# A change to a kernel

A Trainium2 kernel in raw Bass. Each change is traced through the code before it is run; then its result is given, and at the end why.

## The inputs

From the reference program:

~~~python
kernel_name = 'mk_conv_preact_d4_conv_nchw2048_r4_3a6150'
~~~

The reference program's inputs, by name, type and shape:

~~~text
x: float32 [4, 512, 16, 16]
L0_conv_w1: float32 [64, 512]
L0_conv_b1: float32 [64]
L0_conv_w2: float32 [64, 512]
L0_conv_b2: float32 [64]
L0_conv_w3: float32 [512, 512]
L0_conv_b3: float32 [512]
L0_conv_alpha: float32 [1]
L1_conv_conv_w: float32 [512, 512, 1, 9]
L1_conv_conv_b: float32 [512]
L1_conv_prelu_a: float32 []
L2_conv_w1: float32 [64, 512]
L2_conv_b1: float32 [64]
L2_conv_w2: float32 [64, 512]
L2_conv_b2: float32 [64]
L2_conv_w3: float32 [512, 512]
L2_conv_b3: float32 [512]
L2_conv_alpha: float32 [1]
L3_conv_W: float32 [512, 512, 9, 1]
L3_conv_b: float32 [512]
~~~

## The kernel

This version passes the check below. Parts that the changes do not touch are left out, as marked.

~~~python
from contextlib import ExitStack
import concourse.bass as bass
from concourse import mybir
from concourse.alu_op_type import AluOpType as ALU
F32 = mybir.dt.float32
BF16 = mybir.dt.bfloat16
ACT = mybir.ActivationFunctionType
AX_X = mybir.AxisListType.X
P = 128
N = 4
C = 512
K = C // P
T = 16
POS = T * T
PC = POS // P
D = C // 8
G = 32
CG = C // G
COLS = N * T
NC = N * K
# ... lines 21 to 29 stand in the diff
ORDER = [(0, 0), (0, 1), (0, 2), (1, 0), (1, 1), (2, 0), (2, 1), (3, 0), (3, 1),
         (1, 2), (2, 2), (3, 2), (0, 3), (1, 3), (2, 3), (3, 3)]
class NormSems:
    def __init__(self, sem, l):
        self.stats = sem(f"stats_ready{l}")
        if l == 2:
            self.halves = sem("half_stats_ready")
# ... lines 37 to 43 left out
        self.rstd = sem(f"rstd_ready{l}")
        self.neg = sem(f"mean_negated{l}")
        self.done = sem(f"norm_ready{l}")
class AttentionSems:
# ... lines 48 to 55 stand in the diff
        self.r_ready = sem(f"r_ready{l}")
        self.s_mm = sem(f"s_mm{l}")
# ... lines 58 to 61 left out
        self.pt_copied = sem(f"pt_copied{l}")
        self.o_mm = sem(f"o_mm{l}")
# ... lines 64 to 71 stand in the diff
    def __init__(self, sem, l):
        units = range(K)
        self.scaled = sem(f"first_state_scaled{l}")
        self.bias = sem(f"input_bias{l}")
        self.inb = sem(f"inputs_ready{l}")
        self.early = sem(f"first_inputs_ready{l}")
        self.y = [sem(f"products_done{l}_{u}") for u in units]
        if l == 1:
            self.sloped = [sem(f"sloped_branch_ready_{u}") for u in units]
            self.summed = [sem(f"first_products_summed_{u}") for u in units]
# ... lines 82 to 84 left out
        self.state = [sem(f"state_ready{l}_{u}") for u in units]
        self.taken = sem(f"state_taken{l}")
        self.last_in = sem(f"last_input{l}")
        self.result = sem(f"last_strip_done{l}")
def preact_stack(nc, a):
    with ExitStack() as ctx:
        def sb(name, shape, dt=F32):
            return ctx.enter_context(nc.sbuf_tensor(name, shape, dt))
        def sem(name):
            return ctx.enter_context(nc.semaphore(name))
        banks = ctx.enter_context(nc.psum_tensor("banks", [P, 8, 512], F32))
        bank = [banks[:, b] for b in range(8)]
        scores = banks.rearrange("p b c -> p (b c)")[:, 512 - POS:512 + POS]
        x0 = sb("x0", [P, N, K, POS])
        xT = sb("xT", [P, N, PC, C])
        par = sb("par", [P, NPAR])
        ident = sb("ident", [P, P])
        gavg = sb("gavg", [P, P])
        gavg4 = sb("gavg4", [P, P])
        centre = sb("centre", [P, 2, P])
# ... lines 105 to 111 stand in the diff
        dev = sb("dev", [P, NC, SETS])
        dev2 = sb("dev2", [P, NC, SETS])
# ... lines 114 to 122 left out
        rstd = sb("rstd", [P, NC])
        gneg = sb("gneg", [P, NC])
        nmr = sb("nmr", [P, NC])
# ... lines 126 to 132 stand in the diff
        probT = sb("probT", [P, PC, POS])
        mx = sb("mx", [P, PC])
        nmx = sb("nmx", [P, PC])
        rsum = sb("rsum", [P, PC])
        rrec = sb("rrec", [P, PC])
        rel = sb("rel", [P, K, POS])
        rx = sb("rx", [P, K, POS])
        shift = sb("shift", [P, NC])
        shifted = sb("shifted", [P, K, POS])
        state = sb("state", [P, 2, K, COLS])
        inb = sb("inb", [P, T, K, COLS])
        sloped = sb("sloped", [P, K, COLS])
        share = sb("share", [P, 2, K, COLS])
        rest = sb("rest", [P, K, COLS])
        negb = sb("negb", [P, K])
        bmr = sb("bmr", [P, NC])
        oma = sb("oma", [P, 1])
        sign = sb("sign", [P, 1])
        signal = sb("signal", [P, 2])
        signb = sb("signb", [P, K])
        bent = sb("bent", [P, K])
        s_half = [sem(f"first_image_loaded{h}") for h in range(2)]
        s_x = [None] + [sem(f"x_loaded{n}") for n in range(1, N)]
        s_xT = [sem(f"xT_loaded{n}") for n in range(N)]
        s_shift = sem("shift_ready")
# ... lines 158 to 166 left out
        s_zeros = sem("zeros_set")
        s_out = sem("out_stored")
        norm = [NormSems(sem, l) for l in range(4)]
# ... lines 170 to 186 stand in the diff
        by_vector = {0: 3, 2: 2}
        def centred(l, r):
# ... lines 189 to 191 left out
        def images(engine, image):
            image(0, 0, first=True)
            with engine.Fori(0, (N - 2) // 2) as pair:
# ... lines 195 to 200 stand in the diff
        @block.sync
        def _(sp):
            sp.dma_start(x0[:, 0, 0:K // 2], a["x"][:, 0, 0:K // 2]).then_inc(s_half[0], 16)
            sp.dma_start(centre[:], a["centre"]).then_inc(s_gavg, 16)
            sp.dma_start(gavg[:], a["gavg"]).then_inc(s_gavg, 16)
            sp.dma_start(par[:], a["par"]).then_inc(s_small, 16)
            sp.dma_start(ident[:], a["ident"]).then_inc(s_small, 16)
            sp.dma_start(w3[0][:], a["w3_0"]).then_inc(s_w3[0], 16)
            for n in range(1, N):
                sp.dma_start(x0[:, n], a["x"][:, n]).then_inc(s_x[n], 16)
# ... lines 211 to 220 left out
            for p in range(2):
                sp.wait_ge(scan[3].result, (p + 1) * K // 2)
                ks = slice(p * K // 2, (p + 1) * K // 2)
# ... lines 224 to 226 left out
        def _(pe):
            def keep_warm(count, b):
                for _ in range(count):
                    nc.tensor.matmul(bank[b], zeros[:, 0:P], zeros[:], start=True, stop=True)
            def group_means(l, r):
                s = norm[l]
                c0, c1 = norm_rounds(l)[r]
                if in_halves(l, r):
                    pe.wait_ge(s.halves, 2 * K)
                    pe.wait_ge(s_gavg4, 1)
                    nc.tensor.matmul(bank[4][:, 0:K * 2 * SETS], gavg4[:], st4[:, :, :, 1],
                                     start=True, stop=True).then_inc(s.mean, 1)
                    return
                pe.wait_ge(s.stats, c1 if l != 2 else c1 - K)
                nc.tensor.matmul(bank[4][:, 0:(c1 - c0) * SETS], gavg[:], st[:, c0:c1, :, 1],
                                 start=True, stop=True).then_inc(s.mean, 1)
            def group_variances(l, r):
                s = norm[l]
                c0, c1 = norm_rounds(l)[r]
                pe.wait_ge(s.vadd, r + 1)
                if in_halves(l, r):
                    nc.tensor.matmul(bank[5][:, 0:K * 2 * SETS], gavg4[:], vadd4[:], start=True, stop=True)\
                        .then_inc(s.var, 1)
                    return
                nc.tensor.matmul(bank[5][:, 0:(c1 - c0) * SETS], gavg[:], vadd[:, c0:c1],
                                 start=True, stop=True).then_inc(s.var, 1)
            def set_deviations(l, r):
                s = norm[l]
                c0, c1 = norm_rounds(l)[r]
# ... lines 256 to 261 left out
            def summed_variances(l, r):
                s = norm[l]
                c0, c1 = norm_rounds(l)[r]
# ... lines 265 to 269 left out
            def attention(l):
# ... lines 271 to 275 left out
                def relu_branch(xn_s, m, done, ks=range(K)):
                    for k in ks:
                        mm = nc.tensor.matmul(bank[2 + m // 2][:, m % 2 * POS:(m % 2 + 1) * POS],
                                              w3[l][:, k, m * P:(m + 1) * P], xn_s[:, k],
                                              start=(k == 0), stop=(k == K - 1))
                    if done:
                        mm.then_inc(s.a_mm, 1)
                if l == 0:
                    pe.wait_ge(s_small, 32)
                def image(n, h, first=False, last=False):
                    for k in range(K):
                        pe.wait_ge(s.xn_ready, n * K + k + 1)
                        mm = nc.tensor.matmul(bank[1][:, 0:POS], w12[l][:, k], xn[h][:, k],
# ... lines 289 to 307 stand in the diff
                    for ic in range(PC):
                        rows = slice(ic * D, (ic + 1) * D)
# ... lines 310 to 325 stand in the diff
                        for ic in range(PC):
# ... lines 327 to 352 stand in the diff
                for j, (k, m) in enumerate(ORDER):
                    first = all(o[1] != m for o in ORDER[:j])
# ... lines 355 to 357 left out
                    if k not in seen:
                        pe.wait_ge(s.state[k], q + 1)
                        seen.add(k)
                    for c in range(0, P, TILE):
                        mm = nc.tensor.matmul(
# ... lines 363 to 366 left out
            def clear_banks():
                pe.wait_ge(norm[1].gvar, 2)
                for b in range(K, 2 * K):
                    mm = nc.tensor.matmul(bank[b][:, 0:COLS], zeros[:, 0:P], zeros[:, 0:COLS],
                                          start=True, stop=True, skip_group_check=True)
                mm.then_inc(scan[1].cleared, 1)
# ... lines 373 to 379 left out
            def relu_scan():
                pe.wait_ge(s_wc[3], 16)
                with pe.Fori(0, T - 1) as i:
# ... lines 383 to 388 stand in the diff
                    group_means(l, r)
                    keep_warm(WARM_MEANS[l], WARM_BANK[l])
                    summed_variances(l, r)
                else:
                    group_means(l, r)
                    keep_warm(WARM_MEANS[l], WARM_BANK[l])
# ... lines 395 to 407 left out
        def _(act):
            act.dma_start(x0[:, 0, K // 2:], a["x"][:, 0, K // 2:]).then_inc(s_half[1], 16)
            act.dma_start(w12[0][:], a["w12_0"]).then_inc(s_w12[0], 16)
            def attention(l, b12, b3):
                s = att[l]
                def image(n, h, first=False, last=False):
                    act.wait_ge(s.e_mm, n + 1)
                    for rows in (slice(0, D), slice(D, 2 * D)):
                        nc.scalar.activation(e1[rows], bank[1][0:D, 0:POS], ACT.Relu,
# ... lines 417 to 425 stand in the diff
                                             bias=nmx[:, ic:ic + 1], accum_out=rsum[:, ic:ic + 1])\
                            .then_inc(s.exp_done, 1)
                    def normalise_next():
                        act.wait_ge(norm[l].done, 2)
                        for k in range(K):
                            src, dst = image_in(l, n + 1)[:, k], xn[1 - h][:, k]
                            if l == 2:
                                dst = dst.rearrange("p (t j) -> p t j", t=T)
                            c = (n + 1) * K + k
                            nc.scalar.activation(dst, src, ACT.Identity, bias=nmr[:, bass.ds(c, 1)],
                                                 scale=rstd[:, bass.ds(c, 1)]).then_inc(s.xn_ready, 1)
                    for m in range(K):
                        if m == 0:
                            act.wait_ge(s.a_mm, n * 2 + 1)
                        if m == 2:
                            act.wait_ge(s.pt_mm, n * PC + 1)
                            nc.scalar.copy(by_rows(l, probT[:, 0]), in_order(l, bank[1][:, 0:POS])).then_inc(s.pt_copied, 1)
                            if not last and not first:
                                normalise_next()
                            act.wait_ge(s.a_mm, n * 2 + 2)
                        nc.scalar.activation(rel[:, m], bank[2 + m // 2][:, m % 2 * POS:(m % 2 + 1) * POS],
                                             ACT.Relu, bias=par[:, b3 + m:b3 + m + 1]).then_inc(s.r_ready, 1)
# ... lines 448 to 461 stand in the diff
                s = scan[1]
                if isinstance(q, int) and q == 1:
                    act.wait_ge(s.cleared, 1)
                elif not (isinstance(q, int) and q == 0):
                    for k in range(K):
                        act.wait_ge(s.state[k], q)
                if not (isinstance(q, int) and q == 0):
                    nc.scalar.copy(banks[:, K * h:K * h + K, 0:COLS], inb[:, t]).then_inc(s.seeded, 1)
                nc.scalar.activation(share[:, h], inb[:, t], ACT.Identity, scale=oma[:, 0:1]).then_inc(s.share, 1)
# ... lines 471 to 482 stand in the diff
                        step_inputs(i * 2 + EARLY - 1 + h, i * 2 + EARLY + h, h)
                step_inputs(T - 2, T - 1, 0)
                act.wait_ge(s.taken, T - 1)
                step_inputs(T - 1, T - 2, 1)
                with act.Fori(0, (T - 4) // 2) as i:
                    last = i * -2 + (T - 3)
                    for h in range(2):
                        step_inputs(i * 2 + T + h, last + -h, h)
                step_inputs(2 * T - 4, 1, 0)
                act.wait_ge(s.last_in, 1)
                step_inputs(2 * T - 3, 0, 1)
            act.wait_ge(s_zeros, 1)
            nc.scalar.activation(warm[:], zeros[:, 0:1], ACT.Exp)
# ... lines 496 to 503 stand in the diff
            def link(ins):
                chain[0] += 1
                ins.then_inc(s_dve, 1)
                dve.wait_ge(s_dve, chain[0])
            def column_stats(l, n, k, src):
                nc.vector.bn_stats(st[:, n * K + k].rearrange("p a b -> p (a b)"), src).then_inc(norm[l].stats, 1)
# ... lines 510 to 525 stand in the diff
                nc.vector.tensor_scalar(svar4[:], st4[:, :, :, 2], 2 * SETS / POS, EPS, ALU.mult, ALU.add)\
                    .then_inc(s_dve, 1)
                chain[0] += 1
                dve.wait_ge(s.mean, r + 1)
                link(nc.vector.reduce_sum(gmean[:, 0:K], bank[4][:, 0:K * 2 * SETS]
# ... lines 531 to 534 left out
                nc.vector.tensor_tensor(vadd4[:], svar4[:], dev42[:], ALU.add).then_inc(s.vadd, 1)
                nc.vector.tensor_scalar(gneg[:, 0:K], gmean[:, 0:K], -1.0, None, ALU.mult).then_inc(s.neg, 1)
            def set_variances(l, r):
                s = norm[l]
                c0, c1 = norm_rounds(l)[r]
                if in_halves(l, r):
                    half_variances(l, r)
                    return
                dve.wait_ge(s.stats, c1 if l != 2 else c1 - K)
                if centred(l, r):
                    nc.vector.tensor_scalar(svar[:, c0:c1], st[:, c0:c1, :, 2], SETS / POS, EPS, ALU.mult, ALU.add)\
                        .then_inc(s.svar, 1)
                    deviations = bank[7][:, 0:(c1 - c0) * SETS].rearrange("p (c s) -> p c s", s=SETS)
                    dve.wait_ge(s.dev, 1)
                    link(nc.vector.tensor_copy(dev[:, c0:c1], deviations))
                    nc.vector.tensor_tensor(dev2[:, c0:c1], dev[:, c0:c1], dev[:, c0:c1], ALU.mult).then_inc(s.vadd, 1)
                    dve.wait_ge(s.mean, r + 1)
                    link(nc.vector.reduce_sum(gmean[:, c0:c1], bank[4][:, 0:(c1 - c0) * SETS]
                                              .rearrange("p (c s) -> p c s", s=SETS), AX_X))
                    nc.vector.tensor_scalar(gneg[:, c0:c1], gmean[:, c0:c1], -1.0, None, ALU.mult).then_inc(s.neg, 1)
                    return
                nc.vector.tensor_scalar(svar[:, c0:c1], st[:, c0:c1, :, 2], SETS / POS, EPS, ALU.mult, ALU.add)\
                    .then_inc(s_dve, 1)
                chain[0] += 1
                dve.wait_ge(s.mean, r + 1)
                link(nc.vector.reduce_sum(gmean[:, c0:c1], bank[4][:, 0:(c1 - c0) * SETS]
                                          .rearrange("p (c s) -> p c s", s=SETS), AX_X))
                link(nc.vector.tensor_tensor(dev[:, c0:c1], st[:, c0:c1, :, 1],
                                             gmean[:, c0:c1].unsqueeze(2).to_broadcast([P, c1 - c0, SETS]),
                                             ALU.subtract))
                link(nc.vector.tensor_tensor(dev2[:, c0:c1], dev[:, c0:c1], dev[:, c0:c1], ALU.mult))
                nc.vector.tensor_tensor(vadd[:, c0:c1], svar[:, c0:c1], dev2[:, c0:c1], ALU.add).then_inc(s.vadd, 1)
                nc.vector.tensor_scalar(gneg[:, c0:c1], gmean[:, c0:c1], -1.0, None, ALU.mult).then_inc(s.neg, 1)
            def variances(l, r):
                s = norm[l]
                c0, c1 = norm_rounds(l)[r]
# ... lines 571 to 577 left out
            def normalise_first(l):
                for k in range(K):
                    dve.wait_ge(norm[l].rstd, k * 2 // K + 1)
                    dst = xn[0][:, k]
                    if l == 2:
                        dst = dst.rearrange("p (t j) -> p t j", t=T)
                    nc.vector.tensor_scalar(dst, image_in(l, 0)[:, k], gmean[:, k:k + 1], rstd[:, k:k + 1],
                                            ALU.subtract, ALU.mult).then_inc(att[l].xn_ready, 1)
# ... lines 586 to 605 stand in the diff
                    dve.wait_ge(s.exp_done, (n + 1) * PC)
                    nc.vector.reciprocal(rrec[:], rsum[:]).then_inc(s.chain, 1)
                    dve.wait_ge(s.chain, n * 2 + 2)
                    for ic in range(PC):
# ... lines 610 to 631 stand in the diff
                    nc.vector.tensor_copy(by_rows(l, probT[:, 1]), in_order(l, bank[0][:, 0:POS])).then_inc(s.pt_copied, 1)
                    for m in range(2, by_vector[l] if last else K):
                        add_residual(m)
                    for m in range(K):
                        dve.wait_ge(s.o_mm, n * K + m + 1)
                        if last and m >= by_vector[l]:
                            dve.wait_ge(s.rx_pool, m - by_vector[l] + 1)
# ... lines 639 to 666 stand in the diff
                place = slice((N - 1) * T, COLS)
                for ks in (range(K // 2), range(K // 2, K)):
# ... lines 669 to 680 stand in the diff
                nc.vector.tensor_tensor(inb[:, 1:EARLY, :, place], inb[:, 1:EARLY, :, place],
                                        cb.unsqueeze(1).unsqueeze(3).to_broadcast([P, EARLY - 1, K, T]), ALU.add)\
                    .then_inc(s.early, 1)
                def product(k, h):
# ... lines 685 to 696 stand in the diff
                def prelu_sum(q, t, h, k):
                    dve.wait_ge(s.y[k], q + 1)
                    nc.vector.tensor_tensor(rest[:, k], product(k, h), inb[:, t, k], ALU.add).then_inc(s.summed[k], 1)
                def prelu_sloped(q, t, h, k):
                    if isinstance(q, int) and q == 0:
                        dve.wait_ge(s.summed[k], 1)
                    else:
                        dve.wait_ge(s.y[k], q + 1)
                    nc.vector.scalar_tensor_tensor(sloped[:, k], summed(q, k, h), par[:, PA_1:PA_1 + 1],
# ... lines 706 to 713 stand in the diff
                        relu_state(q, t, h, k)
# ... lines 715 to 746 left out
                with dve.Fori(0, (T - 4) // 2) as i:
                    last = i * -2 + (T - 3)
# ... lines 749 to 763 left out
            def signed_constants():
                dve.wait_ge(s_dve, chain[0])
                nc.vector.tensor_scalar(signb[:], par[:, CB_1:CB_1 + K], sign[:, 0:1], None, ALU.mult).then_inc(s_dve, 1)
                chain[0] += 1
                for i, al in enumerate((AL_0, AL_2)):
                    nc.vector.tensor_scalar(signal[:, i:i + 1], par[:, al:al + 1], sign[:, 0:1], None, ALU.mult)\
                        .then_inc(s_dve, 1)
                    chain[0] += 1
                dve.wait_ge(s_dve, chain[0])
# ... lines 773 to 784 stand in the diff
                        half_stats(0, (k,))
                set_variances(l, 0)
                if l == 0:
                    signs()
                variances(l, 0)
# ... lines 790 to 810 stand in the diff
                return signb[:] if l == 1 else par[:, CB_3:CB_3 + K]
            def input_bias(l, r, c0, c1):
                pool.wait_ge(norm[l].done, r + 1)
                nc.gpsimd.tensor_tensor(bmr[:, c0:c1].rearrange("p (n k) -> p n k", k=K),
                                        nmr[:, c0:c1].rearrange("p (n k) -> p n k", k=K),
                                        layer_bias(l).unsqueeze(1).to_broadcast([P, (c1 - c0) // K, K]), ALU.add)\
                    .then_inc(scan[l].bias, 1)
            def inverse_std(l):
                s = norm[l]
                done = 0
                for r, (c0, c1) in enumerate(norm_rounds(l)):
                    width = K // 2 if c1 - c0 == K else c1 - c0
                    pool.wait_ge(s.gvar, r + 1)
                    for c in range(c0, c1, width):
                        nc.gpsimd.tensor_tensor(rstd[:, c:c + width], gvar[:, c:c + width], mhalf[:, c:c + width],
                                                ALU.pow).then_inc(s.rstd, 1)
                        done += 1
                    pool.wait_ge(s.neg, r + 1)
                    pool.wait_ge(s.rstd, done)
                    nc.gpsimd.tensor_tensor(nmr[:, c0:c1], gneg[:, c0:c1], rstd[:, c0:c1], ALU.mult)\
                        .then_inc(s.done, 1)
                    if l in scan:
# ... lines 833 to 866 stand in the diff
                    pool.wait_ge(s.state[u], 1)
                pool.wait_ge(s.early, K + 1)
                if l == 1:
# ... lines 870 to 876 stand in the diff
                        for u in units:
                            pool.wait_ge(s.state[u], t + 1)
                        nc.gpsimd.tensor_tensor(inb[:, t], state[:, 1 - h], bias, ALU.add).then_inc(s.taken, 1)
# ... lines 880 to 886 stand in the diff
                    for h in range(2):
                        add_state(i * 2 + T + h, last + -h, h)
            def signed_weights():
                pool.wait_ge(s_sign, 1)
                for w, loaded, done in ((w12[2], s_w12[2], s_signed12), (w3[2], s_w3[2], s_signed3)):
                    pool.wait_ge(loaded, 16)
                    for k in range(K):
                        nc.gpsimd.tensor_tensor(w[:, k], w[:, k], sign[:, 0:1].to_broadcast([P, w.shape[2]]), ALU.mult)\
                            .then_inc(done, 1)
            pool.wait_ge(s_mhalf, 1)
# ... lines 897 to 906 stand in the diff
    from concourse.bass_utils import run_bass_kernel_spmd
# ... lines 908 to 913 left out
        return np.repeat(np.asarray(v).reshape(1, 1), P, axis=0)
    i = {k: np.asarray(v) for k, v in inputs.items()}
    par = np.concatenate(
# ... lines 917 to 945 left out
~~~

## The check

Each version is built for the chip and then run in the instruction-level simulator with its race detector on. The run must end, and the outputs must be finite and agree with the reference within bounds. A version can fail by a data race, a semaphore race, a deadlock, NaN or inf, wrong values, a read of memory that it has not written, or a refusal by the build. The simulator fills memory that was never written with NaN and refuses most reads of bytes that still belong to an earlier tile.

## Change 1, to the kernel above

~~~diff
--- before.py
+++ after.py
@@ -21,9 +21,9 @@
 EPS = 1e-5
 B12_0, B3_0, AL_0, CB_1, PA_1, B12_2, B3_2, AL_2, CB_3, NPAR = 0, 1, 5, 6, 10, 11, 12, 16, 17, 21
 SETS = 2
-WARM_STATS = [13, 4, 9, 4]
-WARM_MEANS = [1, 1, 3, 1]
-WARM_VARIANCES = [7, 5, 6, 5]
+WARM_STATS = [13, 5, 0, 5]
+WARM_MEANS = [1, 1, 0, 1]
+WARM_VARIANCES = [7, 6, 4, 7]
 WARM_BANK = [3, 3, 3, 3]
 EARLY = 3
 TILE = 64
@@ -48,8 +48,8 @@
     def __init__(self, sem, l):
         self.xn_ready = sem(f"xn_ready{l}")
         if l == 2:
-            self.xnT_mm = sem("xnT_mm")
-            self.xnT_copied = sem("xnT_copied")
+            self.xT_mm = sem("xT_mm")
+            self.xT_copied = sem("xT_copied")
         self.e_mm = sem(f"e_mm{l}")
         self.e_ready = sem(f"e_ready{l}")
         self.a_mm = sem(f"a_mm{l}")
@@ -64,8 +64,7 @@
         self.rx_done = sem(f"rx_done{l}")
         self.rx_half = sem(f"rx_started_by_gpsimd{l}")
         self.rx_pool = sem(f"rx_done_by_gpsimd{l}")
-        if l == 0:
-            self.shifted = sem("shifted_input")
+        self.shifted = sem(f"shifted_input{l}")
         self.x_done = sem(f"x_done{l}")
         self.chain = sem(f"softmax_chain{l}")
 class ScanSems:
@@ -105,7 +104,7 @@
         w12 = {l: sb(f"w12_{l}", [P, K, 2 * D]) for l in (0, 2)}
         w3 = {l: sb(f"w3_{l}", [P, K, C]) for l in (0, 2)}
         wc = {l: sb(f"wc_{l}", [P, K, C]) for l in (1, 3)}
-        xw = sb("xw", [P, T, K, COLS])
+        xw = sb("xw", [P, N, K, POS])
         xh = sb("xh", [P, T, K, COLS])
         st = sb("st", [P, NC, SETS, 3])
         svar = sb("svar", [P, NC, SETS])
@@ -126,7 +125,6 @@
         zeros = sb("zeros", [P, 512], BF16)
         warm = sb("warm", [P, 1])
         xn = [sb(f"xn{s}", [P, K, POS]) for s in range(2)]
-        xnT = sb("xnT", [P, PC, C])
         e1 = sb("e1", [2 * D, POS])
         e2 = sb("e2", [2 * D, POS])
         prob = sb("prob", [P, PC, POS])
@@ -170,17 +168,19 @@
         att = {l: AttentionSems(sem, l) for l in (0, 2)}
         scan = {l: ScanSems(sem, l) for l in (1, 3)}
         s_dve = sem("vector_chain")
-        image_rows = {0: xw, 2: xh}
+        strips = {1: xw.rearrange("p n k (t j) -> p t k n j", j=T), 3: xh.rearrange("p t k (n j) -> p t k n j", n=N)}
+        def by_image(v):
+            return v.rearrange("p k (n j) -> p k n j", n=N)
         def image_in(l, n):
             if l == 0:
                 return x0[:, n]
-            return xw.rearrange("p w k (n h) -> p n k w h", n=N)[:, n]
+            return xw.rearrange("p n k (w h) -> p n k w h", h=T)[:, n]
         def by_rows(l, v):
             return v if l == 0 else v.rearrange("p (h w) -> p w h", w=T)
         def in_order(l, v):
             return v if l == 0 else v.rearrange("p (w h) -> p w h", h=T)
         def image_out(l, n):
-            return image_rows[l].rearrange("p t k (n j) -> p n k t j", n=N)[:, n]
+            return strips[l + 1].rearrange("p t k n j -> p n k t j")[:, n]
         def norm_rounds(l):
             first = K if l in (0, 2) else NC - K
             return [(0, first), (first, NC)]
@@ -195,6 +195,9 @@
                 image(pair * 2 + 1, 1)
                 image(pair * 2 + 2, 0)
             image(N - 1, 1, last=True)
+        turns = [(pc, n) for pc in reversed(range(PC)) for n in range(N)]
+        def turn_bank(g):
+            return bank[(0, 1, 2, 3, 6, 7, 0, 2)[g]]
         def o_bank(m):
             return bank[(4, 7, 5, 6)[m]][:, 0:POS]
         block = ctx.enter_context(nc.Block())
@@ -289,19 +292,13 @@
                                               start=(k == 0), stop=(k == K - 1))
                     mm.then_inc(s.e_mm, 1)
                     if not first:
-                        pe.wait_ge(s.x_done, n * K)
-                    if l == 2:
-                        for pc in range(PC):
-                            for k in range(K):
-                                mm = nc.tensor.transpose(bank[6 + pc][:, k * P:(k + 1) * P],
-                                                         xn[h][:, k, pc * P:(pc + 1) * P], ident[:])
-                            mm.then_inc(s.xnT_mm, 1)
+                        pe.wait_ge(s.r_ready, n * K)
                     if first:
                         if l == 0:
                             pe.wait_ge(s_w3[l], 16)
                         else:
                             pe.wait_ge(s_signed3, K)
-                    ahead = 1 if l == 0 else 0
+                    ahead = 1
                     relu_branch(xn[h], 0, False)
                     relu_branch(xn[h], 1, False, range(ahead))
                     pe.wait_ge(s.e_ready, (n + 1) * 4)
@@ -310,16 +307,18 @@
                         mm = nc.tensor.matmul(scores[:, ic * POS:(ic + 1) * POS],
                                               e1[rows, ic * P:(ic + 1) * P], e2[rows], start=True, stop=True)
                     mm.then_inc(s.s_mm, 1)
-                    if first:
+                    if first and l == 2:
                         group_means(l, 1)
                     if last:
                         group_means(l + 1, 0)
                     relu_branch(xn[h], 1, True, range(ahead, K))
-                    if first:
+                    if first and l == 2:
                         group_variances(l, 1)
                     if last:
                         group_variances(l + 1, 0)
                     relu_branch(xn[h], 2, False)
+                    if first and l == 0:
+                        group_means(l, 1)
                     relu_branch(xn[h], 3, False, range(ahead))
                     pe.wait_ge(s.p_ready, (n + 1) * PC)
                     for jc in range(PC):
@@ -327,26 +326,40 @@
                             mm = nc.tensor.transpose(bank[1 - jc][:, ic * P:(ic + 1) * P],
                                                      prob[:, ic, jc * P:(jc + 1) * P], ident[:])
                         mm.then_inc(s.pt_mm, 1)
+                    if first and l == 0:
+                        group_variances(l, 1)
                     relu_branch(xn[h], 3, True, range(ahead, K))
                     if l == 0:
                         pe.wait_ge(s_xT[n], 16)
                     else:
-                        pe.wait_ge(s.xnT_copied, (n + 1) * PC)
+                        pe.wait_ge(s.xT_copied, N + n + 1)
                     pe.wait_ge(s.pt_copied, (n + 1) * PC)
-                    by_position = xT[:, n] if l == 0 else xnT
+                    if not first:
+                        pe.wait_ge(s.x_done, n * K)
+                    by_position = xT[:, n]
                     for m in range(K):
                         for jc in range(PC):
                             mm = nc.tensor.matmul(o_bank(m),
                                                   by_position[:, jc, m * P:(m + 1) * P], probT[:, jc],
                                                   start=(jc == 0), stop=(jc == PC - 1))
                         mm.then_inc(s.o_mm, 1)
-                        if m == 1:
-                            pe.wait_ge(s.r_ready, (n + 1) * K)
-                if l == 0:
-                    for n in range(N):
-                        image(n, n % 2, first=n == 0, last=n == N - 1)
-                else:
-                    images(pe, image)
+                for n in range(N):
+                    image(n, n % 2, first=n == 0, last=n == N - 1)
+            def turn(gs):
+                s = att[2]
+                for g in gs:
+                    pc, n = turns[g]
+                    if pc == 1:
+                        pe.wait_ge(scan[1].taken, T + T // 2)
+                    else:
+                        pe.wait_ge(scan[1].taken, 2 * T - 2)
+                        pe.wait_ge(scan[1].result, K)
+                    if g >= 6:
+                        pe.wait_ge(s.xT_copied, (1, 3)[g - 6])
+                    for k in range(K):
+                        mm = nc.tensor.transpose(turn_bank(g)[:, k * P:(k + 1) * P],
+                                                 xw[:, n, k, pc * P:(pc + 1) * P], ident[:])
+                    mm.then_inc(s.xT_mm, 1)
             def scan_step(l, q, h, seeded):
                 s = scan[l]
                 seen = set()
@@ -383,6 +396,15 @@
                     for h in range(2):
                         scan_step(3, i * 2 + h, h, False)
             def critical_norm(l, r):
+                if l == 2:
+                    turn(range(0, 4))
+                    group_means(l, r)
+                    turn(range(4, 6))
+                    group_variances(l, r)
+                    turn(range(6, 8))
+                    pe.wait_ge(att[2].xT_copied, 4)
+                    keep_warm(WARM_VARIANCES[l], WARM_BANK[l])
+                    return
                 keep_warm(WARM_STATS[l], WARM_BANK[l])
                 if centred(l, r):
                     set_deviations(l, r)
@@ -417,9 +439,6 @@
                                              bias=par[0:D, b12:b12 + 1]).then_inc(s.e_ready, 1)
                         nc.scalar.activation(e2[rows], bank[1][D:2 * D, 0:POS], ACT.Relu,
                                              bias=par[D:2 * D, b12:b12 + 1]).then_inc(s.e_ready, 1)
-                    if l == 2:
-                        act.wait_ge(s.xnT_mm, n * PC + 1)
-                        nc.scalar.copy(xnT[:, 0], bank[6]).then_inc(s.xnT_copied, 1)
                     act.wait_ge(s.nmx_ready, n + 1)
                     for ic in range(PC):
                         nc.scalar.activation(prob[:, ic], scores[:, ic * POS:(ic + 1) * POS], ACT.Exp,
@@ -448,14 +467,14 @@
                     if first:
                         normalise_next()
                     if last:
-                        scan_inputs(l + 1, image_rows[l], 0, range(N - 1), 1)
+                        scan_inputs(l + 1, 0, range(N - 1), 1)
                 images(act, image)
-            def scan_inputs(l, xr, r, ns, t0, ks=range(K)):
+            def scan_inputs(l, r, ns, t0, ks=range(K)):
                 act.wait_ge(scan[l].bias, r + 1)
                 for n in ns:
                     for k in ks:
                         c = n * K + k
-                        nc.scalar.activation(inb[:, t0:, k, n * T:(n + 1) * T], xr[:, t0:, k, n * T:(n + 1) * T],
+                        nc.scalar.activation(inb[:, t0:, k, n * T:(n + 1) * T], strips[l][:, t0:, k, n],
                                              ACT.Identity, bias=bmr[:, c:c + 1], scale=rstd[:, c:c + 1])\
                             .then_inc(scan[l].inb, 1)
             def step_inputs(q, t, h):
@@ -471,12 +490,12 @@
             def prelu_inputs():
                 s = scan[1]
                 act.wait_ge(s_sign, 1)
-                scan_inputs(1, xw, 1, (N - 1,), EARLY, range(K // 2))
+                scan_inputs(1, 1, (N - 1,), EARLY, range(K // 2))
                 act.wait_ge(s.inb, NC - K)
                 act.wait_ge(s.early, K + 1)
                 step_inputs(0, 1, 0)
                 step_inputs(1, 2, 1)
-                scan_inputs(1, xw, 1, (N - 1,), EARLY, range(K // 2, K))
+                scan_inputs(1, 1, (N - 1,), EARLY, range(K // 2, K))
                 act.wait_ge(s.inb, NC)
                 with act.Fori(0, (T - 1 - EARLY) // 2) as i:
                     for h in range(2):
@@ -496,8 +515,11 @@
             act.wait_ge(s_small, 32)
             attention(0, B12_0, B3_0)
             prelu_inputs()
+            for g, (pc, n) in enumerate(turns):
+                act.wait_ge(att[2].xT_mm, g + 1)
+                nc.scalar.copy(xT[:, n, pc], turn_bank(g)).then_inc(att[2].xT_copied, 1)
             attention(2, B12_2, B3_2)
-            scan_inputs(3, xh, 1, (N - 1,), EARLY)
+            scan_inputs(3, 1, (N - 1,), EARLY)
         @block.vector
         def _(dve):
             chain = [0]
@@ -510,16 +532,17 @@
             def image_stats(l, n):
                 for k in range(K):
                     if l == 0:
+                        if n and k == 0:
+                            dve.wait_ge(s_x[n], 16)
                         if n == 0 and k % (K // 2) == 0:
                             dve.wait_ge(s_half[k // (K // 2)], 16)
                         column_stats(0, n, k, x0[:, n, k])
                     else:
-                        column_stats(2, n, k, xw[:, :, k, n * T:(n + 1) * T])
+                        column_stats(2, n, k, xw[:, n, k])
             def half_stats(h, ks):
-                strips = slice(h * T // 2, (h + 1) * T // 2)
                 for k in ks:
                     nc.vector.bn_stats(st4[:, k, h * SETS:(h + 1) * SETS].rearrange("p a b -> p (a b)"),
-                                       xw[:, strips, k, 0:T]).then_inc(norm[2].halves, 1)
+                                       xw[:, 0, k, h * P:(h + 1) * P]).then_inc(norm[2].halves, 1)
             def half_variances(l, r):
                 s = norm[l]
                 dve.wait_ge(s.halves, 2 * K)
@@ -586,20 +609,27 @@
             def attention(l, alpha):
                 s = att[l]
                 def image(n, h, first=False, last=False):
-                    if l == 0:
-                        dve.wait_ge(s_shift, 1 if first else 2)
+                    def shifted_input():
+                        dve.wait_ge(s_shift, (1 if first else 2) + l)
                         for m in range(K):
-                            nc.vector.tensor_scalar(shifted[:, m], x0[:, n, m], shift[:, bass.ds(n * K + m, 1)],
-                                                    sign[:, 0:1], ALU.add, ALU.mult).then_inc(s.shifted, 1)
-                    if l == 2:
-                        dve.wait_ge(s.xnT_mm, n * PC + 2)
-                        nc.vector.tensor_copy(xnT[:, 1], bank[7]).then_inc(s.xnT_copied, 1)
+                            moved = shift[:, bass.ds(n * K + m, 1)]
+                            if l == 0:
+                                nc.vector.tensor_scalar(shifted[:, m], x0[:, n, m], moved, sign[:, 0:1],
+                                                        ALU.add, ALU.mult).then_inc(s.shifted, 1)
+                            else:
+                                nc.vector.tensor_scalar(in_order(l, shifted[:, m]), image_in(l, n)[:, m],
+                                                        sign[:, 0:1], moved, ALU.mult, ALU.add)\
+                                    .then_inc(s.shifted, 1)
+                    if not first:
+                        shifted_input()
                     dve.wait_ge(s.s_mm, n + 1)
                     nc.vector.reduce_max(mx[:], scores.rearrange("p (c j) -> p c j", c=PC), AX_X)\
                         .then_inc(s.chain, 1)
                     dve.wait_ge(s.chain, n * 2 + 1)
                     nc.vector.tensor_scalar(nmx[:], mx[:], -1.0, None, ALU.mult).then_inc(s.nmx_ready, 1)
-                    if first:
+                    if first and l == 0:
+                        image_stats(l, N - 1)
+                    if first and l == 2:
                         set_variances(l, 1)
                     if last:
                         set_variances(l + 1, 0)
@@ -610,22 +640,22 @@
                         nc.vector.tensor_scalar(prob[:, ic], prob[:, ic], rrec[:, ic:ic + 1],
                                                 alpha, ALU.mult, ALU.mult)\
                             .then_inc(s.p_ready, 1)
+                    if first and l == 0:
+                        set_variances(l, 1)
                     if first:
                         variances(l, 1)
+                        shifted_input()
                     if last:
                         variances(l + 1, 0)
                     def add_residual(m):
                         dve.wait_ge(s.r_ready, n * K + m + 1)
-                        dst, r, x = rx[:, m], rel[:, m], image_in(l, n)[:, m]
-                        if l == 2:
-                            dst, r = by_rows(l, dst), r.rearrange("p (w h) -> p w h", h=T)
+                        dve.wait_ge(s.shifted, n * K + m + 1)
                         if l == 0:
-                            dve.wait_ge(s.shifted, n * K + m + 1)
-                            nc.vector.scalar_tensor_tensor(dst, r, sign[:, 0:1], shifted[:, m], ALU.mult, ALU.add)\
-                                .then_inc(s.rx_done, 1)
+                            nc.vector.scalar_tensor_tensor(rx[:, m], rel[:, m], sign[:, 0:1], shifted[:, m],
+                                                           ALU.mult, ALU.add).then_inc(s.rx_done, 1)
                         else:
-                            nc.vector.scalar_tensor_tensor(dst, x, sign[:, 0:1], r, ALU.mult, ALU.add)\
-                                .then_inc(s.rx_done, 1)
+                            nc.vector.tensor_tensor(by_rows(l, rx[:, m]), in_order(l, rel[:, m]),
+                                                    in_order(l, shifted[:, m]), ALU.add).then_inc(s.rx_done, 1)
                     add_residual(0)
                     add_residual(1)
                     dve.wait_ge(s.pt_mm, n * PC + 2)
@@ -639,28 +669,26 @@
                         else:
                             dve.wait_ge(s.rx_done, n * K + m + 1)
                         o, r = (v.rearrange("p (t j) -> p t j", t=T) for v in (o_bank(m), rx[:, m]))
-                        if l == 0:
-                            nc.vector.scalar_tensor_tensor(image_out(l, n)[:, m], o, rstd[:, bass.ds(n * K + m, 1)],
-                                                           r, ALU.mult, ALU.add).then_inc(s.x_done, 1)
-                        else:
-                            nc.vector.tensor_tensor(image_out(l, n)[:, m], o, r, ALU.add).then_inc(s.x_done, 1)
+                        nc.vector.scalar_tensor_tensor(image_out(l, n)[:, m], o, rstd[:, bass.ds(n * K + m, 1)],
+                                                       r, ALU.mult, ALU.add).then_inc(s.x_done, 1)
                         dve.wait_ge(s.x_done, n * K + m + 1)
                         column_stats(l + 1, n, m, image_out(l, n)[:, m])
                 images(dve, image)
             def strip(v):
-                return v[:, :, 0:(N - 1) * T].rearrange("p k (n j) -> p k n j", j=T)
+                return by_image(v)[:, :, 0:N - 1]
             def wide(v):
                 return v[:, 0:(N - 1) * K].rearrange("p (n k) -> p k n", k=K).unsqueeze(3)\
                     .to_broadcast([P, K, N - 1, T])
-            def last_norm(l, xr):
+            def last_norm(l):
                 set_variances(l, 1)
                 dve.wait_ge(norm[l].done, 1)
-                nc.vector.tensor_tensor(strip(rest), strip(xr[:, 0]), wide(rstd), ALU.mult).then_inc(scan[l].scaled, 1)
+                nc.vector.tensor_tensor(strip(rest), strips[l][:, 0][:, :, 0:N - 1], wide(rstd), ALU.mult).then_inc(scan[l].scaled, 1)
                 variances(l, 1)
                 dve.wait_ge(scan[l].scaled, 1)
                 nc.vector.tensor_tensor(strip(state[:, 0]), strip(rest), wide(nmr), ALU.add)
-            def scan_layer(l, xr, cb):
+            def scan_layer(l, cb):
                 s = scan[l]
+                xr = strips[l]
                 if l == 3:
                     nc.vector.tensor_scalar(negb[:], par[:, CB_3:CB_3 + K], -1.0, None, ALU.mult).then_inc(s_dve, 1)
                     chain[0] += 1
@@ -669,12 +697,12 @@
                     dve.wait_ge(norm[l].rstd, 1 + ks[-1] * 2 // K + 1)
                     for k in ks:
                         c = (N - 1) * K + k
-                        mm = nc.vector.tensor_scalar(state[:, 0, k, place], xr[:, 0, k, place],
+                        mm = nc.vector.tensor_scalar(state[:, 0, k, place], xr[:, 0, k, N - 1],
                                                      gmean[:, c:c + 1], rstd[:, c:c + 1], ALU.subtract, ALU.mult)
                         mm.then_inc(s.state[k], 1)
                     for k in ks:
                         c = (N - 1) * K + k
-                        nc.vector.tensor_scalar(inb[:, 1:EARLY, k, place], xr[:, 1:EARLY, k, place],
+                        nc.vector.tensor_scalar(inb[:, 1:EARLY, k, place], xr[:, 1:EARLY, k, N - 1],
                                                 gmean[:, c:c + 1], rstd[:, c:c + 1], ALU.subtract, ALU.mult)\
                             .then_inc(s.early, 1)
                 dve.wait_ge(s.early, K)
@@ -685,12 +713,14 @@
                     return bank[K * h + k][:, 0:COLS]
                 def is_last(q):
                     return isinstance(q, int) and q == 2 * T - 3
-                def new_state(q, h):
-                    return xr[:, 0] if is_last(q) else state[:, 1 - h]
+                def new_state(q, h, k):
+                    return xr[:, 0, k] if is_last(q) else state[:, 1 - h, k]
+                def like_new(q, v):
+                    return v.rearrange("p (n j) -> p n j", n=N) if is_last(q) else v
                 def relu_state(q, t, h, k):
                     dve.wait_ge(s.y[k], q + 1)
-                    nc.vector.scalar_tensor_tensor(new_state(q, h)[:, k], product(k, h), negb[:, k:k + 1],
-                                                   inb[:, t, k], ALU.max, ALU.add)\
+                    nc.vector.scalar_tensor_tensor(new_state(q, h, k), like_new(q, product(k, h)), negb[:, k:k + 1],
+                                                   like_new(q, inb[:, t, k]), ALU.max, ALU.add)\
                         .then_inc(s.result if is_last(q) else s.state[k], 1)
                 def summed(q, k, h):
                     return rest[:, k] if isinstance(q, int) and q == 0 else product(k, h)
@@ -706,8 +736,8 @@
                                                    share[:, h, k], ALU.mult, ALU.add).then_inc(s.sloped[k], 1)
                 def prelu_state(q, t, h, k):
                     dve.wait_ge(s.sloped[k], q + 1)
-                    nc.vector.scalar_tensor_tensor(new_state(q, h)[:, k], sloped[:, k], bent[:, k:k + 1],
-                                                   summed(q, k, h), ALU.add, ALU.max)\
+                    nc.vector.scalar_tensor_tensor(new_state(q, h, k), like_new(q, sloped[:, k]), bent[:, k:k + 1],
+                                                   like_new(q, summed(q, k, h)), ALU.add, ALU.max)\
                         .then_inc(s.result if is_last(q) else s.state[k], 1)
                 def relu_step(q, t, h):
                     for k in range(K):
@@ -773,12 +803,8 @@
                 nc.vector.tensor_scalar(bent[:], signb[:], oma[:, 0:1], -1.0, ALU.mult, ALU.mult).then_inc(s_sign, 1)
                 dve.wait_ge(s_sign, 1)
             def first_image(l):
-                def stats(n):
-                    if l == 0 and n:
-                        dve.wait_ge(s_x[n], 16)
-                    image_stats(l, n)
                 if l == 0:
-                    stats(0)
+                    image_stats(l, 0)
                 else:
                     for k in range(K):
                         dve.wait_ge(scan[1].result, k + 1)
@@ -790,21 +816,21 @@
                 if l == 0:
                     signed_constants()
                 if l == 2:
-                    stats(1)
+                    image_stats(l, 1)
                 normalise_first(l)
-                for n in range(1 if l == 0 else 2, N):
-                    stats(n)
+                for n in (1, 2) if l == 0 else (2, 3):
+                    image_stats(l, n)
             nc.vector.memset(zeros[:], 0.0).then_inc(s_zeros, 1)
             nc.vector.memset(mhalf[:], -0.5).then_inc(s_mhalf, 1)
             first_image(0)
             attention(0, signal[:, 0:1])
-            last_norm(1, xw)
-            scan_layer(1, xw, signb[:])
+            last_norm(1)
+            scan_layer(1, signb[:])
             dve.wait_ge(scan[1].taken, 2 * T - 2)
             first_image(2)
             attention(2, signal[:, 1:2])
-            last_norm(3, xh)
-            scan_layer(3, xh, par[:, CB_3:CB_3 + K])
+            last_norm(3)
+            scan_layer(3, par[:, CB_3:CB_3 + K])
         @block.gpsimd
         def _(pool):
             def layer_bias(l):
@@ -833,34 +859,31 @@
                         input_bias(l, r, c0, c1)
                         if r == 0:
                             last_residuals(l - 1)
-                    if l == 0:
+                    if l in att:
                         pool.wait_ge(s_small, 32)
                         pool.wait_ge(s.done, r + 1)
-                        nc.gpsimd.tensor_tensor(shift[:, c0:c1], nmr[:, c0:c1],
-                                                par[:, AL_0:AL_0 + 1].to_broadcast([P, c1 - c0]), ALU.mult)\
-                            .then_inc(s_shift, 1)
+                        alpha = par[:, AL_0:AL_0 + 1] if l == 0 else signal[:, 1:2]
+                        nc.gpsimd.tensor_tensor(shift[:, c0:c1], nmr[:, c0:c1], alpha.to_broadcast([P, c1 - c0]),
+                                                ALU.mult).then_inc(s_shift, 1)
             def last_residuals(l):
                 s = att[l]
                 n = N - 1
-                dsts = [rx[:, m] if l == 0 else by_rows(l, rx[:, m]) for m in range(K)]
-                chunks = range(by_vector[l], K)
-                if l == 2:
-                    pool.wait_ge(s.x_done, n * K)
-                    for m in chunks:
-                        nc.gpsimd.tensor_tensor(dsts[m], image_in(l, n)[:, m],
-                                                sign[:, 0:1].unsqueeze(2).to_broadcast([P, T, T]), ALU.mult)\
-                            .then_inc(s.rx_half, 1)
-                for i, m in enumerate(chunks):
+                for i, m in enumerate(range(by_vector[l], K)):
                     pool.wait_ge(s.r_ready, n * K + m + 1)
                     if l == 0:
-                        nc.gpsimd.tensor_tensor(dsts[m], rel[:, m], sign[:, 0:1].to_broadcast([P, POS]), ALU.mult)\
+                        nc.gpsimd.tensor_tensor(rx[:, m], rel[:, m], sign[:, 0:1].to_broadcast([P, POS]), ALU.mult)\
                             .then_inc(s.rx_half, 1)
-                        pool.wait_ge(s.shifted, n * K + m + 1)
-                    pool.wait_ge(s.rx_half, i + 1)
-                    other = shifted[:, m] if l == 0 else rel[:, m].rearrange("p (w h) -> p w h", h=T)
-                    nc.gpsimd.tensor_tensor(dsts[m], dsts[m], other, ALU.add).then_inc(s.rx_pool, 1)
-            def scan_layer(l, xr):
+                        pool.wait_ge(s.rx_half, i + 1)
+                    pool.wait_ge(s.shifted, n * K + m + 1)
+                    if l == 0:
+                        nc.gpsimd.tensor_tensor(rx[:, m], rx[:, m], shifted[:, m], ALU.add).then_inc(s.rx_pool, 1)
+                    else:
+                        pool.wait_ge(s.x_done, n * K)
+                        nc.gpsimd.tensor_tensor(by_rows(l, rx[:, m]), in_order(l, rel[:, m]),
+                                                in_order(l, shifted[:, m]), ALU.add).then_inc(s.rx_pool, 1)
+            def scan_layer(l):
                 s = scan[l]
+                xr = strips[l]
                 units = range(K)
                 bias = layer_bias(l).unsqueeze(2).to_broadcast([P, K, COLS])
                 for u in units:
@@ -870,7 +893,7 @@
                     pool.wait_ge(s.sloped[K - 1], 1)
                 nc.gpsimd.tensor_tensor(inb[:, 0], state[:, 0], bias, ALU.add).then_inc(s.taken, 1)
                 pool.wait_ge(s.taken, 1)
-                nc.gpsimd.tensor_tensor(inb[:, 0], inb[:, 0], xr[:, 0], ALU.add).then_inc(s.last_in, 1)
+                nc.gpsimd.tensor_tensor(by_image(inb[:, 0]), by_image(inb[:, 0]), xr[:, 0], ALU.add).then_inc(s.last_in, 1)
                 with pool.Fori(0, (T - 2) // 2) as i:
                     for h in range(2):
                         t = i * 2 + 1 + h
@@ -880,7 +903,7 @@
                 def add_state(j, t, h):
                     for u in units:
                         pool.wait_ge(s.state[u], j + 1)
-                    nc.gpsimd.tensor_tensor(xr[:, t], xr[:, t], state[:, h], ALU.add).then_inc(s.taken, 1)
+                    nc.gpsimd.tensor_tensor(xr[:, t], xr[:, t], by_image(state[:, h]), ALU.add).then_inc(s.taken, 1)
                 add_state(T - 1, T - 1, 1)
                 with pool.Fori(0, (T - 2) // 2) as i:
                     last = i * -2 + (T - 2)
@@ -897,10 +920,10 @@
             inverse_std(0)
             signed_weights()
             inverse_std(1)
-            scan_layer(1, xw)
+            scan_layer(1)
             inverse_std(2)
             inverse_std(3)
-            scan_layer(3, xh)
+            scan_layer(3)
 def kernel(**inputs):
     import numpy as np
     import concourse.bacc as bacc
~~~

### Trace

1. The hunks in order:
- Warm-up counts change.
- `xnT_mm`/`xnT_copied` become `xT_mm`/`xT_copied`, and `shifted` exists for both attention layers.
- `xw` becomes `[P, N, K, POS]`, and `xnT` goes.
- New views `strips` and `by_image`; `image_in` and `image_out` are rebuilt.
- New `turns` and `turn_bank` with banks 0, 1, 2, 3, 6, 7, 0, 2.
- PE attention: the `x_done` wait moves down, `r_ready` moves up, layer 2 reads `xT`, and the layer 0 round-1 statistics move.
- New `turn` runs inside `critical_norm`.
- ACT: the `xnT` copy goes, `scan_inputs` uses `strips`, and eight `xT` copies are added.
- Vector: statistics read the new layout, `shifted_input` serves both layers, the output always multiplies by `rstd`, and the scan uses strip views.
- Pool: `shift` for both layers, `last_residuals` rewritten, `scan_layer` on `strips`.

2. Does the layout keep each element? `strips[1]` maps `(t j)` to t, k, n, j. `image_out(0, n)` yields `[P, k, t, j]`, the same shape as before. `image_in(2, n)` gives k, w, h. The half statistics read positions 0..127 and 128..255, which are strips 0..7 and 8..15, as before. `xw` stays at 16 KiB per partition and `xnT` frees 4 KiB. The views agree.

3. Is the layer 2 algebra still right? `xT` now holds raw x. Since xn = x·rstd + nmr and the rows of `prob` sum to `signal[:,1]`, the output needs rstd·o + nmr·signal. Pool writes `shift = nmr * signal[:, 1:2]`, and vector forms `x*sign + moved`. Keys stay in w-h order in `xT`; queries are reordered through `by_rows(probT)` and `by_rows(rx)`. The values match.

4. Counts on `s_shift`: layer 0 gives 1 and 2, layer 2 gives 3 and 4. Vector waits for `1 + l` = 3 on the first image and `2 + l` = 4 later. `shifted` reaches n*4+m+1 before each residual. Vector waits for `rx_pool` on the last image of layer 0, so Pool's reads of `shifted` end before layer 2 rewrites it.

5. Does the moved layer 0 round deadlock? Vector issues `image_stats(0, 3)` after `nmx_ready`, so stats reach 16. PE's `group_means` can then run before its `p_ready` wait. Vector scales `prob`, then waits for that mean and raises `vadd`. PE transposes, then waits for `vadd`. `shifted_input` then needs only `s_shift` 1. Every wait has an earlier producer.

6. With `x_done` moved, is bank 4 overwritten early on the last image? `group_means(l + 1, 0)` waits for stats 12. Those are twelve `column_stats`, the last after `dve.wait_ge(s.x_done, 12)`, so all reads of o banks from image 2 have ended. Later O matmuls follow vector's `pt_copied`, which comes after its mean and variance reads. For middle images the new `x_done, n * K` stands before them. Bank 4 is safe.

7. Can ACT overwrite `rel` while vector still reads the prior image? ACT waits for `nmx_ready, n + 1` before the exps, and vector issues that only after the previous image's residuals. Banks 2 and 3 across images are covered by `pe.wait_ge(s.r_ready, n * K)`. These close.

8. `turn` reading `xw`: `taken` is 15 after the forward loop, 16 after t=15, 17 after t=14 and 23 after t=8, so waiting for 24 covers positions 128..255. For pc=0, 30 covers t=1 and `result` K covers t=0. Banks 0..3 were last read by vector in step 28; PE's step 29 waited for `state[k]` 30. Banks 6 and 7 are read in step 29, ended by `result`.

9. The turns by hand: g=0..3 write banks 0..3, g=4,5 banks 6,7. g=6 reuses bank 0 after `xT_copied` 1, and g=7 reuses bank 2 after `xT_copied` 3. ACT's `nc.scalar.copy(xT[:, n, pc], turn_bank(g))` waits for `xT_mm` g+1. The last PE wait in this block is `pe.wait_ge(att[2].xT_copied, 4)`, which makes bank 3 free for `keep_warm`. It says nothing of copies 5 to 8.

10. Who protects the last copies when attention 2 begins? Image 0 first writes bank 1, whose copy g=1 lies within the four. Bank 0, read by g=6, is next written by `scores`, after `pe.wait_ge(s.e_ready, (n + 1) * 4)`. ACT raises `e_ready` after all copies on its FIFO queue, so bank 0 closes. Banks 6 and 7 wait for that too.

11. Is bank 2 closed likewise? `relu_branch(xn[h], 0, False)` writes `bank[2][:, 0:256]`, and `relu_branch(xn[h], 1, False, range(ahead))` writes its upper half. Both stand before the `e_ready` wait. The waits ahead of them are `xn_ready` 1..4, raised by vector's `normalise_first` from Pool's `rstd`, and `s_signed3` from Pool. `if not first` skips `r_ready`. None of these depends on ACT's copy g=7. The wait `xT_copied, N + n + 1` is later, and is only 5 for image 0.

12. Could an omitted line supply it? The left-out lines at the head of PE attention are unchanged and predate `xT_copied`. ACT's first increment after copy 8 is `e_ready`, awaited too late. So ACT's whole-bank read of bank 2 for turn 7 and PE's write there have no ordering. The Trainium skill's PSUM page says that TensorE writing a bank and quadrant while ScalarE reads it is a collision, and that it must be guarded by semaphore. Timing may separate them, since the norm chain is long, but no edge does.

13. Pool's remaining accesses: `by_image(inb[:, 0])`, `xr[:, 0]` and `by_image(state[:, h])` are all `[P, K, N, T]` in SBUF, legal there. `last_residuals(2)` waits for `r_ready`, `shifted` and `x_done` 12 before writing `rx`. These hold.

14. Weighing: shapes, values and progress hold up. The one fault found is the reuse of bank 2, where copy g=7 by ACT and the first ReLU-branch matmul of layer 2 are unordered. The forecast is a data race in PSUM, with some doubt left.

Verdict before the run: it fails with a data race (chance of passing: 27 in 100).

### Result

The version failed with a data race.

~~~text
PsumBankConflict: PSUM bank conflict (core 0): Activation READ(banks) and the earlier PE WRITE(banks) both use PSUM bank 3, partitions 0-31, and nothing orders them: the earlier instruction is PE instruction #169 and engine Activation is only synchronized with PE instructions through #158.
Prior Instruction I-316 :  PE Matmult out=[dt.float32@banks_set+1536:[[4096, 128], [1, 512]]] in=[dt.bfloat16@zeros_set:[[512, 128], [1, 512]], dt.bfloat16@zeros_set:[[512, 128], [1, 128]]] start_tensor_calc=True stop_tensor_calc=True tile_size=(128, 128) tile_position=(0, 0) 
Current Instruction I-942 : ACT Activation wait:S[a_mm0]>=8 out=[dt.float32@rel_set+512:[[1024, 128], [1, 256]]] in=[dt.float32@banks_set+1536:[[4096, 128], [1, 256]], dt.float32@par_set+3:[[21, 128], [1, 1]], 1, 0] func=ActivationFunctionType.Relu  update:S[r_ready0]++1
~~~

## Trying a fix

Activation I-942 reads bank 3, columns 0 to 255, for `rel[:, 2]` after `a_mm0` reaches 8: image 3 of layer 0. PE I-316, #169, writes all 512 columns from `zeros`, so it is `keep_warm`, likely the one opening `critical_norm(1, 1)`. Activation is synchronized with PE only through #158. The deleted `pe.wait_ge(s.r_ready, (n + 1) * K)` held PE in every image. Its replacement, `n * K`, acts at the next image, and image 3 has none. A repair can await count N * K after the image loop, which serves both layers without restoring the wait inside each image. The same slip stands after `turn`: PE awaits four copies, while copy 8 still reads bank 2, which layer 2's first ReLU branch writes. It needs count 8.

~~~diff
--- before.py
+++ after.py
@@ -346,4 +346,5 @@
                 for n in range(N):
                     image(n, n % 2, first=n == 0, last=n == N - 1)
+                pe.wait_ge(s.r_ready, N * K)
             def turn(gs):
                 s = att[2]
@@ -405,4 +406,5 @@
                     pe.wait_ge(att[2].xT_copied, 4)
                     keep_warm(WARM_VARIANCES[l], WARM_BANK[l])
+                    pe.wait_ge(att[2].xT_copied, len(turns))
                     return
                 keep_warm(WARM_STATS[l], WARM_BANK[l])
~~~

The sixteenth `r_ready` follows every read of banks 2 and 3 by the ReLU activations, so the warm-up matmuls come after them. The eighth `xT_copied` closes bank 2 before layer 2. Both counts are final totals whose producers need only matmuls already issued, so neither wait should deadlock. The remaining risk is another fault of this large change, hidden by the early stop, perhaps involving left-out lines; the traced counts make a pass more likely. Chance of passing: 83 in 100.

The patched version passed the check.

The run confirms that awaiting `r_ready` 16 after the image loop orders the warm-up. It cures the fault, also on a chip by the code's order, though not run there. No run tested the `xT_copied` 8 hunk alone; it gives up overlap between the last copies and layer 2's first matmuls. The `keep_warm` call site was guessed. "need only matmuls already issued" is false: ACT also awaits vector's `nmx_ready`.

## Why change 1 failed

The deciding rule comes from the check's message and the Trainium skill's PSUM page: guard a bank and quadrant by semaphore. Before the change, `pe.wait_ge(s.r_ready, (n + 1) * K)` did so. The waits that remain, `pt_copied` 8 and `x_done` 12, do not: ACT raises its `pt_copied` before it reads bank 3. A chip could be harmed too, by a collision or by zeros replacing the unread branch; not run.

The trace in hindsight. The forecast was right, but by a wrong cause: step 14 chose copy g=7 in bank 2, which the message does not name.

Step 1 is incomplete in "`r_ready` moves up": the threshold also fell from `(n + 1) * K` to `n * K`, 16 to 12 on image 3. Step 7 tested only "across images" and not what follows the last one.

Step 14 is false in "shapes, values and progress hold up" as to values: warming can zero the unread bank 3.

The bank 2 doubt of steps 11 and 12, which leaned on left-out lines, is unsettled by the runs. The patched version does not have it: PE waits for `xT_copied` 8 before the first branch matmul of layer 2.

To carry over. When a PE wait on a PSUM reader is moved to the start of the next loop trip with a lower count, check what PE writes into those banks after the last trip, warm-up matmuls included.
